# A change to a kernel

A Trainium2 kernel in raw Bass. Each change is traced through the code before it is run; then its result is given, and at the end why.

## The inputs

From the reference program:

~~~python
kernel_name = 'mk_gnn_resnorm_d2_gnn_r64_b9f274'
~~~

The reference program's inputs, by name, type and shape:

~~~text
x: float32 [100000, 128]
src: int32 [25000]
dst: int32 [25000]
edge_attr_3: float32 [25000, 3]
L0_gnn_W1: float32 [128, 131]
L0_gnn_b1: float32 [128]
L0_gnn_W2: float32 [128, 256]
L1_gnn_Wq: float32 [3, 128, 128]
L1_gnn_bq: float32 [3, 128]
L1_gnn_Wk: float32 [3, 128, 128]
L1_gnn_bk: float32 [3, 128]
L1_gnn_Wv: float32 [3, 128, 128]
L1_gnn_bv: float32 [3, 128]
L1_gnn_Ws: float32 [3, 128, 128]
L1_gnn_bs: float32 [3, 128]
~~~

## The kernel

This version passes the check below. Parts that the changes do not touch are left out, as marked.

~~~python
import numpy as np
import concourse.bass as bass
from concourse import mybir
from concourse.alu_op_type import AluOpType as ALU
from contextlib import ExitStack
FP32 = mybir.dt.float32
BF16 = mybir.dt.bfloat16
I32 = mybir.dt.int32
U8 = mybir.dt.uint8
ACT = mybir.ActivationFunctionType
N_NODES, N_EDGES, D = 100000, 25000, 128
P = 128
J = 4
T = P * J
NT = -(-N_EDGES // T)
NC = NT * J
NS = NC * P
HC = NC // 2
LAYERS = 3
DENSE_TILES = -(-N_NODES // T)
UNROLL = 4
FIRST = -UNROLL
SPLIT = 96
SKIP_AT = LAYERS * (D + 1)
LAST_AT = SKIP_AT + LAYERS * D
NBIAS = LAST_AT + D
BIG = 1.0e30
EPS = 1e-5
SKIP = 1.0e6
def iterations_end(last):
    return UNROLL * -(-(NT + last + 1) // UNROLL)
MAP_LAST, SRC_LAST, DST_LAST, A_LAST, B_LAST = 0, 7, 7, 4, 7
A_EVERY = 4
FIRSTM_AT = (1, 3, 5, 7, NT, NT + 1, NT + 3, NT + 5)
DST_NODES_UNTIL = 44
MAP_NODES = FIRST
SRC_NODES = MAP_NODES + iterations_end(MAP_LAST) - FIRST
DST_NODES = SRC_NODES + iterations_end(SRC_LAST) - FIRST
A_NODES = [DST_NODES + DST_NODES_UNTIL - FIRST + l * (iterations_end(A_LAST) - FIRST) // A_EVERY for l in range(LAYERS)]
def gnn_program(nc, x, xsrc_idx, xdst_idx, slot_ids, dst_pad, wT, w1a, w1b, w2a, w2b,
                wqT, wkT, bq, wv, bv, ws, bs, bs_col, out):
    ctx = ExitStack()
    with ctx:
        def sb(name, shape, dt=FP32):
            return ctx.enter_context(nc.sbuf_tensor(name, shape, dt))
        def pb(name, shape=(P, 512), dt=FP32):
            return ctx.enter_context(nc.psum_tensor(name, list(shape), dt))
        def sem(name):
            return ctx.enter_context(nc.semaphore(name))
        U = [nc.dram_tensor(f"u{l}", (2 * NS, D), FP32).ap() for l in range(LAYERS)]
        msg_d = nc.dram_tensor("msg_d", (NS, D), FP32).ap()
        hs_d = nc.dram_tensor("hs_d", (NS, D), FP32).ap()
        skip_d = nc.dram_tensor("skip_d", (NS, D), FP32).ap()
        map_d = nc.dram_tensor("map_d", (N_NODES, 1), FP32).ap()
        found_d = nc.dram_tensor("found_d", (NT, P, J), FP32).ap()
        srcslot_d = nc.dram_tensor("srcslot_d", (NT, P, J), I32).ap()
        scat_d = nc.dram_tensor("scat_d", (NT, P, J), I32).ap()
        ord_d = nc.dram_tensor("ord_d", (1, NS), U8).ap()
        ident = sb("ident", [P, P])
        one = sb("one", [1, P])
        w1a_s, w2a_s, w2b_s = sb("w1a_s", [P, D]), sb("w2a_s", [P, D]), sb("w2b_s", [P, D])
        w1b_s = sb("w1b_s", [4, D])
        ws_s, wv_s = sb("ws_s", [P, LAYERS, D]), sb("wv_s", [P, LAYERS, D])
        a_s = sb("a_s", [P, LAYERS, D + 1])
        bscol_s = sb("bscol_s", [P, LAYERS])
        biases = sb("biases", [SPLIT, NBIAS], BF16)
        parts = sb("parts", [SPLIT, P], BF16)
        ordrow = sb("ordrow", [P, NS], U8)
        firstm = sb("firstm", [P, NS], U8)
        ordcol = sb("ordcol", [P, NC])
        endcol = sb("endcol", [P, NC])
        logit_c = sb("logit_c", [P, NC])
        alpha_c = sb("alpha_c", [P, NC])
        h = [HC, 2, P]
        nb, notstart, last, notlast = sb("nb", h), sb("notstart", h), sb("last", h), sb("notlast", h)
        va, vb, vc, vd = sb("va", h), sb("vb", h), sb("vc", h), sb("vd", h)
        incol = sb("incol", [HC, 2])
        nostart_row, nb_row, nolast_row = sb("nostart_row", [1, NC]), sb("nb_row", [1, NC]), sb("nolast_row", [1, NC])
        crow = sb("crow", [1, NC + 1])
        fixidx = sb("fixidx", [HC, 2], I32)
        fixrow = sb("fixrow", [HC, 2, D])
        ccol = sb("ccol", [HC, 4])
        xr = sb("xr", [P, 4, J, D])
        xT = sb("xT", [P, 2, T])
        yb = sb("yb", [P, 2, J, D])
        x1 = sb("x1", [P, 4, J, D])
        x1T = sb("x1T", [P, 2, T])
        h1T = sb("h1T", [P, 2, T])
        h2T = sb("h2T", [P, 2, T])
        zb = sb("zb", [P, 4, J, D])
        ob = sb("ob", [P, 2, J, D])
        stat = sb("stat", [P, 2, J, 6])
        mv = sb("mv", [P, 2, 2, J, 2])
        rs, ri = sb("rs", [P, 2, J]), sb("ri", [P, 4, 2, J])
        fbias = sb("fbias", [P, 4, J])
        eps_s = sb("eps_s", [P, 1])
        gi = sb("gi", [P, 4, J], I32)
        gm = sb("gm", [P, 4, J], I32)
        slotv = sb("slotv", [P, 4, J])
        er = sb("er", [P, 4, J, D + 1])
        eT = sb("eT", [P, 2, T])
        ey = sb("ey", [P, 4, J, D])
        e1 = sb("e1", [P, 2, J, D])
        e1T = sb("e1T", [P, 2, T])
        g1T = sb("g1T", [P, 2, T])
        g2T = sb("g2T", [P, 2, T])
        rr = sb("rr", [P, 4, J, D])
        r1, r2 = rr[:, 0:2], rr[:, 2:4]
        mrow = sb("mrow", [P, 2, J, D])
        sel = sb("sel", [P, 2, J, P])
        wt = sb("wt", [4, 2, T])
        found = sb("found", [P, 2, J])
        zcol = sb("zcol", [P, 1])
        di, dp, dn, slot_i = sb("di", h, I32), sb("dp", h, I32), sb("dn", h, I32), sb("slot_i", h, I32)
        ordb = sb("ordb", h, U8)
        idx_all = sb("idx_all", [P, NC], I32)
        slot_all = sb("slot_all", [P, NC])
        wqT_s, wkT_s = sb("wqT_s", [P, LAYERS, D]), sb("wkT_s", [P, LAYERS, D + 1])
        bq_s = sb("bq_s", [P, LAYERS])
        minus = ob.rearrange("p a j f -> p (a j f)")[:, 0:800]
        lg = sb("lg", [P, 2, J])
        junk = sb("junk", [P, J, D + 1])
        estat = sb("estat", [P, J, 6])
        emv = sb("emv", [P, 2, J, 2])
        ers, eri, ebias = sb("ers", [P, J]), sb("eri", [P, 2, J]), sb("ebias", [P, 2, J])
        bank = [pb(f"bank{k}") for k in range(8)]
        s_w, s_b, s_seg, s_mapset, s_id, s_iota = (sem(n) for n in ("s_w", "s_b", "s_seg", "s_mapset", "s_id", "s_iota"))
        skip_in = [sem(f"skip_in{k}") for k in range(4)]
        x_in = [sem(f"x_in{k}") for k in range(4)]
        o_out = [sem(f"o_out{k}") for k in range(2)]
        dA, dB, dC, dD, dE, dF = (sem(f"pe_d{n}") for n in "ABCDEF")
        xT_r, x1T_r, h1T_r, h2T_r = (sem(n) for n in ("xT_r", "x1T_r", "h1T_r", "h2T_r"))
        cN = sem("cN")
        sqN, oN = sem("sqN"), sem("oN")
        KN, KT = 6, 4
        Z, Y, X1 = 1, 2, 5
        block = ctx.enter_context(nc.Block())
        def pipeline(eng, step, last, nodes_from=None, every=1, nodes_until=None, back=10):
            end, block = iterations_end(last), UNROLL * every
            def node_at(i):
                if nodes_from is None or i % every or (nodes_until is not None and i >= nodes_until):
                    return None
                return nodes_from + (i - FIRST) // every
            def stages(i):
                edge = [0 <= i - s < NT for s in range(-2, back + 1)]
                n = node_at(i - i % every)
                return edge + [n is not None and 0 <= n - s < DENSE_TILES for s in range(-3, 11)]
            def run(i, known, turn=0):
                n = node_at(known)
                if n is None:
                    node = (0, 0, lambda s: False)
                else:
                    node = (turn * UNROLL + n if known is not i else n, n % UNROLL, lambda s: 0 <= n - s < DENSE_TILES)
                step(i, known % UNROLL, lambda s: 0 <= known - s < NT, node)
            i = FIRST
            while i < end:
                blocks = 0
                while i + block * (blocks + 1) <= end and all(
                        stages(k) == stages(i) for k in range(i + block * blocks, i + block * (blocks + 1))):
                    blocks += 1
                if blocks > 1:
                    with eng.Fori(0, blocks) as r:
                        for k in range(i, i + block):
                            run(r * block + k, k, r)
                    i += block * blocks
                else:
                    for k in range(i, i + UNROLL):
                        run(k, k)
                    i += UNROLL
        def settle(eng):
            eng.sem_inc(s_passed, 1)
        def after(eng, chain, n):
            if not (isinstance(n, int) and n <= 0):
                eng.wait_ge(chain, n)
        def count(base, t, k=1):
            return t * k + (base + k)
        def slot_count(base, t, u, ring, by=16):
            return (t - u) * (by // ring) + (base + by)
        def node_slots(ring, u):
            return 16 * len(range(u, DENSE_TILES, ring))
        def in_slot(ring, u, phases, by=16):
            return by * phases * len(range(u, NT, ring))
        def bias_rows(at, n, copies):
            return biases[:, at:at + n].unsqueeze(1).broadcast_to([SPLIT, copies, n])
        def node_row(t):
            return t * T if not isinstance(t, int) else min(t * T, N_NODES - T)
        def rows_of(a, r0):
            return a[bass.ds(r0, T), :].rearrange("(p j) f -> p j f", p=P)
        def step_at(i, step):
            return i * KN + (step - KN)
        def node_load(sp, i, u, on):
            if on(-2):
                t, k = i + 2, (u + 2) % 4
                if not isinstance(t, int) or t >= 4:
                    sp.wait_ge(cN, step_at(t - 3, Y))
                sp.dma_start(xr[:, k], rows_of(x, node_row(t))).then_inc(x_in[k], 16)
        def node_store(sp, i, u, on):
            if on(9):
                t, k = i - 9, (u - 9) % 2
                sp.wait_ge(oN, count(0, t))
                if isinstance(t, int) and t == DENSE_TILES - 1:
                    sp.wait_ge(o_out[1 - k], node_slots(2, 1 - k))
                sp.dma_start(rows_of(out, node_row(t)), ob[:, k]).then_inc(o_out[k], 16)
        def node_pe(pe, i, u, on):
            if on(0):
                t, k = i, u % 4
                pe.wait_ge(x_in[k], slot_count(0, t, k, 4))
                if on(5):
                    pe.wait_ge(h1T_r, count(0, i - 5))
                elif on(1):
                    pe.wait_ge(xT_r, count(0, i - 1))
                for j in range(J):
                    mm = nc.tensor.transpose(bank[0][:, j * P:(j + 1) * P], xr[:, k, j, :], ident[:, :])
                mm.then_inc(dA, 1)
            if on(6):
                t, k = i - 6, (u - 6) % 2
                pe.wait_ge(h2T_r, count(0, t))
                pe.wait_ge(x1T_r, count(0, min(i - 4, DENSE_TILES - 1) if isinstance(i, int) else i - 4))
                if on(7) and not on(4):
                    pe.wait_ge(cN, step_at(i - 1, Z))
                nc.tensor.matmul(bank[2][:, :].rearrange("p (j f) -> p j f", j=J), parts[:, :],
                                 bias_rows(LAST_AT, D, J), start=True, stop=False)
# ... lines 223 to 226 left out
            if on(1):
                t, k = i - 1, (u - 1) % 2
                pe.wait_ge(xT_r, count(0, t))
                if on(6):
                    pe.wait_ge(h2T_r, count(0, i - 6))
                elif on(2):
                    pe.wait_ge(cN, step_at(i - 1, Y))
                for j in range(J):
                    mm = nc.tensor.matmul(bank[1][:, j * P:(j + 1) * P], xT[:, k, j * P:(j + 1) * P], w2a_s[:, :],
                                          start=True, stop=True)
                mm.then_inc(dB, 1)
            if on(4):
                t, k = i - 4, u % 2
                pe.wait_ge(x1T_r, count(0, t))
                pe.wait_ge(xT_r, count(0, min(i, DENSE_TILES - 1) if isinstance(i, int) else i))
                if on(5) and not on(0):
                    pe.wait_ge(h1T_r, count(0, t - 1))
                nc.tensor.matmul(bank[0][:, :], ws_s[:, 0, :], x1T[:, k, :], start=True, stop=True).then_inc(dD, 1)
            if on(3):
                t, k = i - 3, (u - 3) % 4
                pe.wait_ge(cN, step_at(t + 2, X1))
                if on(6):
                    pe.wait_ge(cN, step_at(i, Z))
                elif on(4):
                    pe.wait_ge(x1T_r, count(0, i - 4))
                for j in range(J):
                    mm = nc.tensor.transpose(bank[2][:, j * P:(j + 1) * P], x1[:, k, j, :], ident[:, :])
                mm.then_inc(dC, 1)
            if on(5):
                t, k = i - 5, (u - 5) % 2
                pe.wait_ge(h1T_r, count(0, t))
                pe.wait_ge(cN, step_at(min(i, DENSE_TILES) if isinstance(i, int) else i, Y))
                if on(6) and not on(1):
                    pe.wait_ge(h2T_r, count(0, t - 1))
                nc.tensor.matmul(bank[1][:, :], ws_s[:, 1, :], h1T[:, k, :], start=True, stop=True).then_inc(dE, 1)
        def node_x(act, i, u, on):
            if on(0):
                t, k = i, u % 2
                act.wait_ge(dA, count(0, t))
                if on(2):
                    act.wait_ge(dB, count(0, t - 2))
                nc.scalar.activation(xT[:, k, :], bank[0][:, :], ACT.Copy).then_inc(xT_r, 1)
        def node_act(act, i, u, on):
            if on(2) or on(7):
                act.wait_ge(cN, step_at(i, 0))
                root(mv[:, (u - 1) % 2, before(on), :, 1], rs[:, before(on)], sqN)
            if on(4):
                t, k = i - 4, u % 2
                act.wait_ge(dD, count(0, t))
                if on(6):
                    act.wait_ge(dE, count(0, t - 2))
                nc.scalar.activation(h1T[:, k, :], bank[0][:, :], ACT.Relu, bias=bscol_s[:, 0:1]).then_inc(h1T_r, 1)
            if on(3):
                t, k = i - 3, (u - 3) % 2
                act.wait_ge(dC, count(0, t))
                if on(5):
                    act.wait_ge(dD, count(0, t - 2))
                nc.scalar.activation(x1T[:, k, :], bank[2][:, :], ACT.Copy).then_inc(x1T_r, 1)
            if on(5):
                t, k = i - 5, (u - 5) % 2
                act.wait_ge(dE, count(0, t))
                if on(7):
                    act.wait_ge(dF, count(0, t - 2))
                nc.scalar.activation(h2T[:, k, :], bank[1][:, :], ACT.Relu, bias=bscol_s[:, 1:2]).then_inc(h2T_r, 1)
        def node_out(act, i, u, on):
            if on(8):
                t, k = i - 8, u % 2
                act.wait_ge(cN, step_at(i - 1, 5))
                if on(10):
                    act.wait_ge(o_out[k], slot_count(0, t - 2, k, 2))
                for j in range(J):
                    op = nc.scalar.activation(ob[:, k, j, :], zb[:, u % 4, j, :], ACT.Identity,
                                              scale=ri[:, u % 4, 0, j:j + 1], bias=fbias[:, u % 4, j:j + 1])
                op.then_inc(oN, 1)
        def passed(dve, chain, at):
            after(dve, chain, at)
            dve.sem_inc(chain, 1)
        def sums(dve, rows, chain, at):
            after(dve, chain, at)
            for src, st in rows:
                for j in range(J):
                    op = nc.vector.bn_stats(st[:, j, :], src[:, j, :])
            op.then_inc(chain, 1)
        def means(dve, rows, chain, at):
            dve.wait_ge(chain, at)
            settle(dve)
            for st, m in rows:
                for j in range(J):
                    op = nc.vector.bn_aggr(m[:, j, :], st[:, j, :])
            op.then_inc(chain, 1)
        def root(variance, r, done):
            nc.scalar.activation(r, variance, ACT.Sqrt, bias=eps_s[:, 0:1]).then_inc(done, 1)
        def minus_mean(out, m, inv):
            return nc.vector.scalar_tensor_tensor(out, m[:, :, 0], -1.0, inv, ALU.mult, ALU.mult)
        def before(on):
            return slice(0 if on(7) else 1, 2 if on(2) else 1)
        def has_sums(on):
            return on(1) or on(6)
        def had_sums(on):
            return on(2) or on(7)
        def node_zy(dve, i, u, on):
            if not (has_sums(on) or had_sums(on)):
                return
            at = step_at(i, 0)
            after(dve, cN, at - 1)
            if on(6):
                dve.wait_ge(dF, count(0, i - 6))
                if on(10):
                    dve.wait_ge(oN, count(0, i - 10))
                nc.vector.tensor_tensor(zb[:, (u - 6) % 4], bank[2][:, :].rearrange("p (j f) -> p j f", j=J),
                                        x1[:, (u - 6) % 4], ALU.add).then_inc(cN, 1)
            else:
                passed(dve, cN, at)
            if on(1):
                dve.wait_ge(dB, count(0, i - 1))
                nc.vector.scalar_tensor_tensor(yb[:, (u - 1) % 2], bank[1][:, :].rearrange("p (j f) -> p j f", j=J), 0.0,
                                               xr[:, (u - 1) % 4], ALU.max, ALU.add).then_inc(cN, 1)
            else:
                passed(dve, cN, at + 1)
        def node_inv(dve, i, u, on):
            at = step_at(i, 0)
            if had_sums(on):
                dve.wait_ge(sqN, count(0, i - 2))
                nc.vector.reciprocal(ri[:, (u - 7) % 4, before(on)], rs[:, before(on)]).then_inc(cN, 1)
            elif has_sums(on):
                passed(dve, cN, at + 2)
        def node_sums(dve, i, u, on):
            at = step_at(i, 0)
            if has_sums(on):
                sums(dve, [(zb[:, (u - 6) % 4], stat[:, 0])] * on(6) + [(yb[:, (u - 1) % 2], stat[:, 1])] * on(1), cN, at + 2)
            elif had_sums(on):
                passed(dve, cN, at + 3)
        def node_norm(dve, i, u, on):
            at, r = step_at(i, 0), (u - 1) % 2
            if had_sums(on):
                dve.wait_ge(cN, at + 3)
                if on(7):
                    op = minus_mean(fbias[:, (u - 7) % 4], mv[:, r, 0], ri[:, (u - 7) % 4, 0])
                if on(2):
                    for j in range(J):
                        op = nc.vector.tensor_scalar(x1[:, (u - 2) % 4, j, :], yb[:, u % 2, j, :], mv[:, r, 1, j, 0:1],
                                                     ri[:, (u - 7) % 4, 1, j:j + 1], ALU.subtract, ALU.mult)
                op.then_inc(cN, 1)
            elif has_sums(on):
                passed(dve, cN, at + 4)
        def node_means(dve, i, u, on):
            at, r = step_at(i, 0), u % 2
            if has_sums(on):
                means(dve, [(stat[:, 0], mv[:, r, 0])] * on(6) + [(stat[:, 1], mv[:, r, 1])] * on(1), cN, at + 4)
            elif had_sums(on):
                passed(dve, cN, at + 5)
        def edge_inv(dve, s, k, i, u, on, chain, at, roots):
            if on(s + 1):
                dve.wait_ge(e_sq, count(roots, i - s - 1))
                nc.vector.reciprocal(eri[:, (u - s - 1) % 2], ers[:, :]).then_inc(chain, 1)
            elif on(s):
                passed(dve, chain, at + k)
        def edge_sums(dve, s, k, i, u, on, chain, at, src):
            if on(s):
                sums(dve, [(src, estat)], chain, at + k)
            elif on(s + 1):
                passed(dve, chain, at + k + 1)
        def edge_means(dve, s, k, i, u, on, chain, at):
            if on(s):
                means(dve, [(estat, emv[:, (u - s) % 2])], chain, at + k + 2)
            elif on(s + 1):
                passed(dve, chain, at + k + 3)
        def edge_minus_mean(dve, s, k, i, u, on, chain, at):
            r = (u - s - 1) % 2
            if on(s + 1):
                dve.wait_ge(chain, at + k + 1)
                minus_mean(ebias[:, r], emv[:, r], eri[:, r]).then_inc(chain, 1)
            elif on(s):
                passed(dve, chain, at + k + 2)
        def edge_rows(a, t, base=0):
            return a[bass.ds(t * T + base, T), :].rearrange("(j p) f -> p j f", p=P)
        i_in = [sem(f"i_in{k}") for k in range(4)]
        m_out = [sem(f"m_out{k}") for k in range(4)]
        g_in = [sem(f"g_in{k}") for k in range(4)]
        f_in = [sem(f"f_in{k}") for k in range(2)]
        f_out = [sem(f"f_out{k}") for k in range(2)]
        w_in = [sem(f"w_in{k}") for k in range(2)]
        S_out = [[sem(f"S_out{n}{k}") for k in range(2)] for n in range(4)]
        s_e, s_a, s_v = ([sem(f"S_{w}{n}") for n in range(m)] for w, m in (("pe", 8), ("act", 7), ("dve", 1)))
        ti_in = [sem(f"ti_in{k}") for k in range(4)]
        tg_in = [sem(f"tg_in{k}") for k in range(4)]
        rows_in = [sem(f"rows_in{k}") for k in range(4)]
        t_out = [sem(f"t_out{k}") for k in range(2)]
        t_e, t_v = ([sem(f"T_{w}{n}") for n in range(3)] for w in ("pe", "dve"))
        t_a = sem("t_a")
        ai_in = [sem(f"ai_in{k}") for k in range(4)]
        ag_in = [sem(f"ag_in{k}") for k in range(4)]
        ah_out = [sem(f"ah_out{k}") for k in range(4)]
        as_out = [sem(f"as_out{k}") for k in range(2)]
        a_e, a_v = ([sem(f"A_{w}{n}") for n in range(m)] for w, m in (("pe", 3), ("dve", 2)))
        a_a = sem("a_a")
        b_out = [sem(f"b_out{k}") for k in range(2)]
        b_e, b_v = ([sem(f"B_{w}{n}") for n in range(m)] for w, m in (("pe", 2), ("dve", 3)))
        b_a = sem("b_a")
        bi_in = [sem(f"bi_in{k}") for k in range(4)]
        s_tail, s_row, s_crow, s_col, s_chain = (sem(n) for n in ("s_tail", "s_row", "s_crow", "s_col", "s_chain"))
        s_lt, s_exp, s_al, s_at, s_arg = (sem(n) for n in ("s_lt", "s_exp", "s_al", "s_at", "s_arg"))
        s_p0, s_p1, s_p2, s_ordout, s_ordin, s_scout = (sem(n) for n in ("s_p0", "s_p1", "s_p2", "s_ordout", "s_ordin", "s_scout"))
        s_prep, s_fixi, s_fixg, s_fixw, s_fd, s_fc, s_fo, s_wt = (sem(n) for n in (
            "s_prep", "s_fixi", "s_fixg", "s_fixw", "s_fd", "s_fc", "s_fo", "s_wt"))
        s_fin = [sem(f"s_fin{k}") for k in range(2)]
        s_vl = sem("s_vl")
        s_passed = sem("s_passed")
        e_sq = sem("e_sq")
        e_o = sem("e_o")
        a_k = sem("a_k")
        def chunk_rows(v):
            return v.rearrange("p (j f) -> p j f", j=J)
        def wait_all(eng, pairs):
            for s, n in pairs:
                eng.wait_ge(s, n)
        node_end = [(o_out[k], node_slots(2, k)) for k in range(2)]
        prep_end = [(s_w, 160), (s_p0, 2), (s_ordin, 16), (s_scout, 16), (s_mapset, 16)]
        map_end = [(m_out[k], in_slot(4, k, 1, 64)) for k in range(4)]
        src_end = [(q[k], in_slot(2, k, 1)) for q in S_out for k in range(2)] + [(s_prep, len(FIRSTM_AT))]
        dst_end = [(q[k], in_slot(2, k, 1)) for q in (t_out, f_out) for k in range(2)]
        def nodes_seen(l):
            if l == LAYERS - 1:
                return node_end
            n = A_NODES[l + 1] - 1
            return [(xT_r, n + 1), (x1T_r, n - 2), (h1T_r, n - 3), (h2T_r, n - 4), (oN, n - 7), (cN, step_at(n, KN))]
        def a_end(l):
            return ([(ah_out[k], in_slot(4, k, l + 1)) for k in range(4)]
                    + [(as_out[k], in_slot(2, k, l + 1)) for k in range(2)]
                    + [(a_v[0], 5 * NT * (l + 1))] + nodes_seen(l))
        def b_end(l):
            return ([(b_out[k], in_slot(2, k, l + 1)) for k in range(2)] + [(b_v[1], 4 * NT * (l + 1))]
                    if l < LAYERS - 1 else [])
        def select(t, k, weight, done, chunks=range(J)):
            for j in chunks:
                cols = bass.ds(t * T + j * P, P)
                c = bass.ds(t * J + j, 1)
                if weight is None:
                    op = nc.vector.tensor_scalar(sel[:, k, j, :], ordrow[:, cols], ordcol[:, c], None, ALU.is_equal)
                else:
                    op = nc.vector.tensor_scalar(sel[:, k, j, :], ordrow[:, cols], ordcol[:, c], weight[:, c],
                                                 ALU.is_equal, ALU.mult)
            if j == J - 1:
                op.then_inc(done, 1)
        def carry(dve, t, k, j, ps, chain, at):
            after(dve, chain, at + j)
            before = g1T[:, k, j * P - 1:j * P] if j else g1T[:, 1 - k, T - 1:T]
            if isinstance(t, int) and t == 0 and j == 0:
                before = zcol[:, :]
            nc.vector.scalar_tensor_tensor(g1T[:, k, j * P:(j + 1) * P], firstm[:, bass.ds(t * T + j * P, P)],
                                           before, ps[:, j * P:(j + 1) * P], ALU.mult, ALU.add).then_inc(chain, 1)
        def over_chunks_dve(dve, q, kind, a, b, o):
            rev = kind == "back"
            ops = (ALU.add, ALU.max) if kind == "max" else (ALU.mult, ALU.add)
            first = -BIG if kind == "max" else 0.0
            coef = {"max": nb_row, "add": nostart_row, "back": nolast_row}[kind]
            def within(initial):
                for k in range(2):
                    w = slice(None, None, -1) if rev else slice(None)
                    op = nc.vector.tensor_tensor_scan(o[:, k, w], a[:, k, w], b[:, k, w],
                                                      incol[:, k:k + 1] if initial is None else initial, *ops)
                return op
            within(first).then_inc(s_tail, 1)
            nc.vector.memset(crow[:, NC:NC + 1] if rev else crow[:, 0:1], first).then_inc(s_chain, 1)
            dve.wait_ge(s_row, q + 1)
            ends = bank[6][0:1, 0:NC]
            if rev:
                nc.vector.tensor_tensor_scan(crow[:, NC - 1::-1], coef[:, ::-1], ends[:, ::-1], first, *ops).then_inc(s_crow, 1)
            else:
                nc.vector.tensor_tensor_scan(crow[:, 1:NC + 1], coef[:, :], ends, first, *ops).then_inc(s_crow, 1)
            dve.wait_ge(s_col, q + 1)
            nc.vector.tensor_copy(incol[:, :], bank[7][0:HC, 0:2]).then_inc(s_chain, 1)
            dve.wait_ge(s_chain, 3 * q + 2)
            within(None).then_inc(s_chain, 1)
            dve.wait_ge(s_chain, 3 * q + 3)
        def over_chunks_pe(pe, q, kind, o):
            rev = kind == "back"
            pe.wait_ge(s_tail, q + 1)
            if q:
                pe.wait_ge(s_crow, q)
            e = 0 if rev else P - 1
            for k in range(2):
                mm = nc.tensor.matmul(bank[6][0:1, k * HC:(k + 1) * HC], o[:, k, e:e + 1], ident[0:HC, 0:HC],
                                      start=True, stop=True)
            mm.then_inc(s_row, 1)
            pe.wait_ge(s_crow, q + 1)
            pe.wait_ge(s_chain, 3 * q + 1)
            f = 1 if rev else 0
            for k in range(2):
                mm = nc.tensor.matmul(bank[7][0:HC, k:k + 1], crow[0:1, f + k * HC:f + (k + 1) * HC], one[0:1, 0:1],
                                      start=True, stop=True)
            mm.then_inc(s_col, 1)
        def ends_view(shift):
            return bass.AP(dst_pad.tensor, shift, [[P, HC], [HC * P, 2], [1, P]])
        bias_raw = sel.rearrange("p a j e -> p (a j e)")[0:SPLIT, 0:NBIAS]
        bias_rest = rr.rearrange("p a j e -> p (a j e)")[0:SPLIT, 0:NBIAS]
        bq_wide = x1[:, 0].rearrange("p j f -> p (j f)")[:, 0:LAYERS * SPLIT]
        @block.sync
        def _(sp):
            for a, b in ((w1a_s, w1a), (w1b_s, w1b), (w2a_s, w2a), (w2b_s, w2b)):
                sp.dma_start(a[:, :], b).then_inc(s_w, 16)
            for a, b in ((ws_s, ws), (wv_s, wv), (wqT_s, wqT), (wkT_s, wkT)):
                sp.dma_start(a[:, :, :], b).then_inc(s_w, 16)
            sp.dma_start(bq_s[:, :], bq).then_inc(s_w, 16)
            sp.dma_start(bscol_s[:, :], bs_col).then_inc(s_w, 16)
            for a, shift in ((dp, 0), (di, 1), (dn, 2)):
                sp.dma_start(a[:, :, :], ends_view(shift)).then_inc(s_seg, 16)
            sp.dma_start(slot_all[:, :].rearrange("p (t j) -> p t j", j=J),
                         slot_ids.rearrange("t p j -> p t j")).then_inc(s_seg, 16)
            sp.dma_start(bias_raw[:, SKIP_AT:LAST_AT], bass.AP(bs.tensor, 0, [[0, SPLIT], [1, LAYERS * D]])).then_inc(s_b, 16)
            sp.dma_start(bias_rest[:, 0:LAYERS * D], bass.AP(bv.tensor, 0, [[0, SPLIT], [1, LAYERS * D]])).then_inc(s_b, 16)
            sp.wait_ge(s_p0, 1)
            sp.dma_start(map_d.rearrange("(p n) o -> p (n o)", p=125), minus[0:125, :]).then_inc(s_mapset, 16)
            sp.wait_ge(s_p1, 1)
            sp.dma_start(bass.AP(ord_d.tensor, 0, [[P, HC], [HC * P, 2], [1, P]]), ordb[:, :, :]).then_inc(s_ordout, 16)
            sp.wait_ge(s_ordout, 16)
            sp.dma_start(ordrow[:, :], bass.AP(ord_d.tensor, 0, [[0, P], [1, NS]])).then_inc(s_ordin, 16)
            sp.wait_ge(s_p2, 1)
            sp.dma_start(scat_d.rearrange("t p j -> p t j"),
                         idx_all[:, :].rearrange("p (t j) -> p t j", j=J)).then_inc(s_scout, 16)
            wait_all(sp, prep_end)
            def map_step(i, u, on, node):
                node_load(sp, *node)
                if on(-2):
                    t, k = i + 2, (u + 2) % 4
                    if not isinstance(t, int) or t >= 4:
                        sp.wait_ge(m_out[k], slot_count(0, t - 4, k, 4, 64))
                        settle(sp)
                    sp.dma_start(gi[:, k, :], scat_d[bass.ds(t, 1)].rearrange("o p j -> p (o j)")).then_inc(i_in[k], 16)
                    sp.dma_start(slotv[:, k, :], slot_ids[bass.ds(t, 1)].rearrange("o p j -> p (o j)")).then_inc(i_in[k], 16)
                node_store(sp, *node)
            pipeline(sp, map_step, MAP_LAST, MAP_NODES)
            wait_all(sp, map_end)
            def src_step(i, u, on, node):
                node_load(sp, *node)
                if on(-2):
                    t, k = i + 2, (u + 2) % 4
                    if not isinstance(t, int) or t >= 4:
                        sp.wait_ge(g_in[k], slot_count(0, t - 4, k, 4, 64))
                        settle(sp)
                    sp.dma_start(gi[:, k, :], xsrc_idx[bass.ds(t, 1)].rearrange("o p j -> p (o j)")).then_inc(
                        i_in[k], 16)
                if on(0):
                    t, k = i, u % 2
                    if on(2):
                        sp.wait_ge(s_e[1], count(0, t - 2))
                        settle(sp)
                    sp.dma_start(wt[:, k, :], wT[:, bass.ds(t * T, T)]).then_inc(w_in[k], 16)
                if on(2):
                    t, k = i - 2, u % 2
                    sp.wait_ge(s_a[1], count(0, t))
                    settle(sp)
                    sp.dma_start(edge_rows(msg_d, t), mrow[:, k]).then_inc(S_out[0][k], 16)
                if on(3):
                    t, k = i - 3, (u - 3) % 2
                    sp.wait_ge(s_v[0], (i - 2) * 5 + 4)
                    settle(sp)
                    sp.dma_start(edge_rows(U[0], t, NS), e1[:, k]).then_inc(S_out[1][k], 16)
                if on(6):
                    t, k = i - 6, u % 2
                    sp.wait_ge(s_a[4], count(0, t))
                    settle(sp)
                    sp.dma_start(edge_rows(U[1], t, NS), r1[:, k]).then_inc(S_out[2][k], 16)
                if on(7):
                    t, k = i - 7, (u - 7) % 2
                    sp.wait_ge(s_a[6], count(0, t))
                    settle(sp)
                    sp.dma_start(edge_rows(U[2], t, NS), r2[:, k]).then_inc(S_out[3][k], 16)
                node_store(sp, *node)
            pipeline(sp, src_step, SRC_LAST, SRC_NODES)
            wait_all(sp, src_end)
            def dst_step(i, u, on, node):
                node_load(sp, *node)
                if on(-2):
                    t, k = i + 2, (u + 2) % 4
                    if not isinstance(t, int) or t >= 4:
                        sp.wait_ge(tg_in[k], slot_count(0, t - 4, k, 4, 128))
                        settle(sp)
                    sp.dma_start(gi[:, k, :], xdst_idx[bass.ds(t, 1)].rearrange("o p j -> p (o j)")).then_inc(
                        ti_in[k], 16)
                    sp.dma_start(gm[:, k, :], xsrc_idx[bass.ds(t, 1)].rearrange("o p j -> p (o j)")).then_inc(
                        ti_in[k], 16)
                    if not isinstance(t, int) or t >= 4:
                        sp.wait_ge(t_e[1], count(0, t - 4))
                        settle(sp)
                    sp.dma_start(rr[:, k], edge_rows(msg_d, t)).then_inc(rows_in[k], 16)
                if on(2):
                    t, k, k4 = i - 2, u % 2, (u - 2) % 4
                    sp.wait_ge(tg_in[k4], slot_count(0, t, k4, 4, 128))
                    settle(sp)
                    sp.dma_start(found_d[bass.ds(t, 1)].rearrange("o p j -> p (o j)"), found[:, k, :]).then_inc(
                        f_out[k], 16)
                if on(7):
                    t, k = i - 7, (u - 7) % 2
                    sp.wait_ge(e_o, count(0, t))
                    settle(sp)
                    sp.dma_start(edge_rows(U[0], t), e1[:, k]).then_inc(t_out[k], 16)
                node_store(sp, *node)
            pipeline(sp, dst_step, DST_LAST, DST_NODES, nodes_until=DST_NODES_UNTIL)
            wait_all(sp, dst_end)
            sp.dma_start(logit_c[:, :].rearrange("p (t j) -> p t j", j=J), found_d.rearrange("t p j -> p t j")).then_inc(s_fd, 16)
            sp.wait_ge(s_fc, 3)
            sp.dma_start(srcslot_d.rearrange("t p j -> p t j"),
                         idx_all[:, :].rearrange("p (t j) -> p t j", j=J)).then_inc(s_fo, 16)
            sp.wait_ge(s_fo, 16)
            def fix(l):
                sp.wait_ge(s_fixg, 32 * (l + 1))
                for k in range(2):
                    sp.dma_start(bass.AP(U[l].tensor, (k * HC * P + P - 1) * D, [[P * D, HC], [1, D]]),
                                 fixrow[:, k, :]).then_inc(s_fixw, 16)
                sp.wait_ge(s_fixw, 32 * (l + 1))
            for l in range(LAYERS):
                fix(l)
                def a_step(i, u, on, node, l=l):
# ... lines 641 to 669 left out
                    node_store(sp, *node)
                pipeline(sp, a_step, A_LAST, A_NODES[l], A_EVERY, back=6)
                wait_all(sp, a_end(l))
                def b_step(i, u, on, node, l=l):
# ... lines 674 to 696 left out
        def _(gp):
# ... lines 698 to 707 left out
            def map_step(i, u, on, node):
                if on(-1):
                    t, k = i + 1, (u + 1) % 4
                    gp.wait_ge(i_in[k], slot_count(0, t, k, 4, 32))
                    settle(gp)
                    for j in range(J):
                        gp.indirect_dma_start(map_d, bass.IndirectOffsetOnAxis(gi[:, k, j:j + 1], 0), slotv[:, k, j:j + 1],
                                              None, bounds_check=N_NODES - 1, oob_is_err=False).then_inc(m_out[k], 16)
# ... lines 716 to 734 left out
            def dst_step(i, u, on, node):
                if on(1):
# ... lines 737 to 745 left out
                    for j in range(J):
                        gp.indirect_dma_start(er[:, k, j, 0:D], None, x, bass.IndirectOffsetOnAxis(gi[:, k, j:j + 1], 0)
                                              ).then_inc(tg_in[k], 16)
                        gp.indirect_dma_start(found[:, k2, j:j + 1], None, map_d,
                                              bass.IndirectOffsetOnAxis(gm[:, k, j:j + 1], 0)).then_inc(tg_in[k], 16)
            pipeline(gp, dst_step, DST_LAST, DST_NODES, nodes_until=DST_NODES_UNTIL)
            wait_all(gp, dst_end)
            gp.wait_ge(s_fo, 16)
            for l in range(LAYERS):
# ... lines 755 to 758 left out
                def a_step(i, u, on, node, l=l):
                    if on(0):
                        t, k = i, u % 4
                        gp.wait_ge(ai_in[k], slot_count(in_slot(4, k, l), t, k, 4))
                        if not isinstance(t, int) or t >= 4:
                            gp.wait_ge(a_v[0], count(l * NT * 5, t - 4, 5))
                            gp.wait_ge(ah_out[k], slot_count(in_slot(4, k, l), t - 4, k, 4))
                            settle(gp)
                        for j in range(J):
                            gp.indirect_dma_start(er[:, k, j, 0:D], None, U[l],
                                                  bass.IndirectOffsetOnAxis(gi[:, k, j:j + 1], 0)).then_inc(ag_in[k], 16)
                pipeline(gp, a_step, A_LAST, A_NODES[l], A_EVERY, back=6)
                wait_all(gp, a_end(l))
                if l < LAYERS - 1:
                    wait_all(gp, b_end(l))
            def out_step(i, u, on, node):
                if on(7):
                    t, k = i - 7, (u - 7) % 4
                    k2 = (u - 7) % 2
                    gp.wait_ge(bi_in[k], slot_count(0, t, k, 4))
                    gp.wait_ge(e_o, count(NT, t))
                    settle(gp)
                    for j in range(J):
                        gp.indirect_dma_start(out, bass.IndirectOffsetOnAxis(gi[:, k, j:j + 1], 0), e1[:, k2, j, :],
                                              None, bounds_check=N_NODES - 1, oob_is_err=False).then_inc(s_fin[k2], 16)
# ... lines 784 to 786 left out
        def _(pe):
# ... lines 788 to 810 left out
            def src_step(i, u, on, node):
# ... lines 812 to 857 left out
                if on(5):
                    t, k = i - 5, (u - 5) % 2
                    pe.wait_ge(s_a[3], count(0, t))
                    pe.wait_ge(s_a[0], count(0, min(i, NT - 1) if isinstance(i, int) else i))
                    if on(6) and not on(0):
                        pe.wait_ge(s_a[4], count(0, t - 1))
                    for j in range(J):
                        mm = nc.tensor.transpose(bank[3][:, j * P:(j + 1) * P], g1T[:, k, j * P:(j + 1) * P], ident[:, :])
                    mm.then_inc(s_e[5], 1)
                    pe.wait_ge(s_a[1], count(0, min(i - 1, NT - 1) if isinstance(i, int) else i - 1))
                    if on(6) and not on(1):
                        pe.wait_ge(s_a[5], count(0, t - 1))
                    nc.tensor.matmul(bank[4][:, :], ws_s[:, 1, :], g1T[:, k, :], start=True, stop=True).then_inc(s_e[6], 1)
                if on(6):
                    t, k = i - 6, u % 2
                    pe.wait_ge(s_a[5], count(0, t))
                    pe.wait_ge(s_v[0], (min(i - 1, NT - 1) if isinstance(i, int) else i - 1) * 5 + 1)
                    if on(7) and not on(1):
                        pe.wait_ge(s_a[6], count(0, t - 1))
# ... lines 877 to 881 left out
            def dst_step(i, u, on, node):
# ... lines 883 to 901 left out
                if on(3):
# ... lines 903 to 911 left out
                    mm.then_inc(t_e[2], 1)
            pipeline(pe, dst_step, DST_LAST, DST_NODES, nodes_until=DST_NODES_UNTIL)
            wait_all(pe, dst_end)
            for l in range(LAYERS):
                b0 = l * NT
                def a_step(i, u, on, node, l=l, b0=b0):
# ... lines 918 to 928 left out
                    if on(2):
# ... lines 930 to 948 left out
                        mm.then_inc(a_e[2], 1)
                pipeline(pe, a_step, A_LAST, A_NODES[l], A_EVERY, back=6)
                wait_all(pe, a_end(l))
                for k in range(2):
# ... lines 953 to 991 left out
        def _(act):
            def edge_out(k, y):
                for j in range(J):
                    op = nc.scalar.activation(e1[:, k, j, :], y[:, j, :], ACT.Identity,
                                              scale=eri[:, k, j:j + 1], bias=ebias[:, k, j:j + 1])
                op.then_inc(e_o, 1)
            wait_all(act, prep_end)
            def map_step(i, u, on, node):
                node_x(act, *node)
                node_act(act, *node)
                node_out(act, *node)
# ... lines 1003 to 1052 left out
            def dst_step(i, u, on, node):
# ... lines 1054 to 1065 left out
                if on(6):
# ... lines 1067 to 1070 left out
                    edge_out(k, ey[:, (u - 6) % 4])
            pipeline(act, dst_step, DST_LAST, DST_NODES, nodes_until=DST_NODES_UNTIL)
            wait_all(act, dst_end)
            for l in range(LAYERS):
                b0 = l * NT
                def a_step(i, u, on, node, l=l, b0=b0):
# ... lines 1077 to 1090 left out
                    node_out(act, *node)
                pipeline(act, a_step, A_LAST, A_NODES[l], A_EVERY, back=6)
                wait_all(act, a_end(l))
                act.wait_ge(s_arg, l + 1)
                nc.scalar.activation(va[:, :, :], va[:, :, :], ACT.Exp).then_inc(s_exp, 1)
                def b_step(i, u, on, node, l=l, b0=b0):
                    if on(4):
                        t, k = i - 4, u % 2
                        act.wait_ge(b_e[1], count(b0, t))
                        if on(6):
                            act.wait_ge(b_out[k], slot_count(in_slot(2, k, l), t - 2, k, 2))
                        nc.scalar.activation(e1[:, k], chunk_rows(bank[2 + u % 4][:, :]), ACT.Relu).then_inc(b_a, 1)
# ... lines 1103 to 1124 left out
        def _(dve):
            steps = [1]
            def link(op):
                steps[0] += 1
                op.then_inc(s_vl, 1)
                dve.wait_ge(s_vl, steps[0])
# ... lines 1131 to 1187 left out
            def map_step(i, u, on, node):
                for part in (node_zy, node_inv, node_sums, node_norm, node_means):
                    part(dve, *node)
# ... lines 1191 to 1223 left out
            def dst_step(i, u, on, node):
                chain, at = t_v[2], (i - 4) * 5
                def add_carry(j):
                    if on(2):
                        carry(dve, i - 2, u % 2, j, bank[4 + 2 * (u % 2)], t_v[1], (i - 2) * 4)
# ... lines 1229 to 1256 left out
                edge_means(dve, 4, 1, i, u, on, chain, at)
            pipeline(dve, dst_step, DST_LAST, DST_NODES, nodes_until=DST_NODES_UNTIL)
            wait_all(dve, dst_end)
            dve.wait_ge(s_fd, 16)
# ... lines 1261 to 1266 left out
            for l in range(LAYERS):
                b0 = l * NT
                def a_step(i, u, on, node, l=l, b0=b0):
# ... lines 1270 to 1292 left out
                    if l == LAYERS - 1 and on(3):
# ... lines 1294 to 1297 left out
                        nc.vector.tensor_tensor(mrow[:, k], chunk_rows(bank[6][:, :]), ey[:, k4], ALU.add).then_inc(a_k, 1)
                pipeline(dve, a_step, A_LAST, A_NODES[l], A_EVERY, back=6)
                wait_all(dve, a_end(l))
                dve.wait_ge(s_lt, l + 1)
# ... lines 1302 to 1319 left out
                    def add_carry(j):
                        if on(2):
                            carry(dve, i - 2, u % 2, j, bank[u % 2], b_v[1], (i - 2) * 4 + b0 * 4)
# ... lines 1323 to 1339 left out
def kernel(**inputs):
# ... lines 1341 to 1346 left out
    def tiles(v):
        return _np.ascontiguousarray(v.reshape(NT, J, P).transpose(0, 2, 1))
    src, dst = get["src"], get["dst"]
    fill = _np.zeros(pad, _np.int32)
# ... lines 1351 to 1374 left out
    for name, a in arrays.items():
        a = _np.ascontiguousarray(a)
        given[f"in_{name}"] = a
        args[name] = nc.dram_tensor(f"in_{name}", a.shape, _mybir.dt.from_np(a.dtype), kind="ExternalInput").ap()
    args["out"] = nc.dram_tensor("out_rows", (N_NODES, D), _mybir.dt.float32, kind="ExternalOutput").ap()
    gnn_program(nc, **args)
    return _run(nc, [given], core_ids=[0]).results[0]["out_rows"]
~~~

## The check

Each version is built for the chip and then run in the instruction-level simulator with its race detector on. The run must end, and the outputs must be finite and agree with the reference within bounds. A version can fail by a data race, a semaphore race, a deadlock, NaN or inf, wrong values, a read of memory that it has not written, or a refusal by the build. The simulator fills memory that was never written with NaN and refuses most reads of bytes that still belong to an earlier tile. The race detector takes semaphore waits and drains, with what follows from them, as order. Queue order serves between TensorE's matmuls and transposes, except in the row-tile case below; on another engine it does not order a compute instruction's write after an earlier compute instruction's read, whatever the distance. It also counts as data races, when nothing orders them, two engines on one PSUM bank and 32-partition quadrant, reads included; two matmuls from different row tiles of one tiling mode into one bank and quadrant; and two Pool instructions in which different Q7 cores both read or both write the same 16 partitions, the cores being counted from each operand's start partition. A wait on an engine's compute instruction covers its earlier compute instructions. Most reads of SBUF or PSUM bytes last written under another tensor's name are refused, padding included.

## Change 1, to the kernel above

~~~diff
--- before.py
+++ after.py
@@ -32,7 +32,7 @@
 MAP_LAST, SRC_LAST, DST_LAST, A_LAST, B_LAST = 0, 7, 7, 4, 7
 A_EVERY = 4
 FIRSTM_AT = (1, 3, 5, 7, NT, NT + 1, NT + 3, NT + 5)
-DST_NODES_UNTIL = 44
+DST_NODES_UNTIL = 52
 MAP_NODES = FIRST
 SRC_NODES = MAP_NODES + iterations_end(MAP_LAST) - FIRST
 DST_NODES = SRC_NODES + iterations_end(SRC_LAST) - FIRST
~~~

### Trace

1. The diff has one hunk, `DST_NODES_UNTIL = 44` to `52`. It alters how many dst iterations carry a node step, and through `A_NODES` the first node number of each A layer. It touches node banks 0, 1 and 2, rings `xr`, `yb`, `x1`, `zb` and `ob`, semaphores `xT_r`, `x1T_r`, `h1T_r`, `h2T_r`, `oN` and `cN`, and the thresholds in `nodes_seen`. No shape or allocation changes.

2. Constants. T = 512, so NT = 49 and DENSE_TILES = 196. `iterations_end` gives 52 for last 0, 60 for last 7 and 56 for last 4. MAP_NODES = -4, SRC_NODES = -4+52+4 = 52, DST_NODES = 52+60+4 = 116. Before, A_NODES[0] = 116+44+4 = 164 and the step per layer is 60//4 = 15, giving 164, 179, 194. After: 172, 187, 202.

3. Is the node numbering still contiguous? In dst, `node_at(i)` = 116+(i+4) for i = -4..51, giving 116..171. Layer 0 takes i = -4, 0, ..., 52, giving 172..186. Layer 1 gives 187..201 and layer 2 gives 202..216. No number is skipped or repeated. The last store is tile 195 at n = 204, by `if on(9)`, which lies in layer 2.

4. Do ring slots keep their phase? Each start moved by 8, a multiple of 4: 172%4 = 0, 187%4 = 3, 202%4 = 2, as 164, 179 and 194 had. Inside `Fori`, `turn * UNROLL + n` still adds 4 per turn of 16 iterations. The cut at 52 falls on a block edge, since blocks start at -4+4m. The slots are consistent.

5. Do the eight new dst iterations, i = 44..51, upset the node chain? Their nodes are 164..171, where `0 <= n - s < 196` holds for every s from -3 to 10, so each node takes its steady branches. For example, the `node_pe` wait before bank 0 is `h1T_r` at `count(0, i-5)`, 160 for n = 164, reached by node 163. Edge predicates turn off from i = 47 (`on(-2)`), and `stages` differs there, so these blocks are unrolled with separate predicates for nodes and edges. The printed node waits use only node semaphores. `dst_step` is partly left out, so its hidden edge banks are not judged.

6. Layer 0's end wait: `n = A_NODES[l + 1] - 1` = 186. It asks xT_r 187, x1T_r 184, h1T_r 183, h2T_r 182, oN 179 and cN = 186*6 = 1116. `node_x` at n = 186 handles t = 186 and brings xT_r to 187. `node_act` with `on(3)` handles t = 183, giving x1T_r 184; `on(4)` gives h1T_r 183; `on(5)` gives h2T_r 182; `node_out` with `on(8)` gives oN 179. All thresholds are reached exactly.

7. Layer 1's end wait: n = A_NODES[2]-1 = 201. The list becomes `(xT_r, n + 1)` = 202, x1T_r 199, h1T_r 198, h2T_r 197, oN 194 and cN 1206. Can xT_r reach 202? The increment is `nc.scalar.activation(xT[:, k, :], bank[0][:, :], ACT.Copy).then_inc(xT_r, 1)` under `if on(0)`, with `on` = `0 <= n - s < DENSE_TILES`. It fires for n = 0..195 only, so xT_r stops at 196. Nodes 196..201 add nothing.

8. Does anything clamp the threshold or supply the missing counts? `nodes_seen` returns `node_end` only for l == LAYERS - 1, so l = 1 takes the raw formula with no `min`. Elsewhere `min(i, DENSE_TILES - 1)` clamps this semaphore, which agrees with one count per tile and a ceiling of 196. x1T_r, h1T_r and h2T_r likewise end at 196, below 199, 198 and 197. With the old constant n was 193, asking 194, 191, 190 and 189, all below 196.

9. Are the other two members reachable? cN: `has_sums or had_sums` holds up to n = 202 (`on(7)`: 202-7 = 195), with six counts per step starting at n = 1, so after node 201 it is 1206. oN at node 201 stands at 194. These close. The block is at xT_r.

10. Who waits? `wait_all(sp, a_end(l))`, and the same call in gp, pe, act and dve, stands directly after each A pipeline. All five queues stop there at l = 1, `act` included, the only printed issuer of xT_r. Layer 2's nodes, behind those waits, begin at 202, where `on(0)` is false, so they could not lift it either.

11. Weighing. The dst tail and layer 0 close on their printed waits, and `node_at` and the slots stay consistent. The layer 1 end wait asks 202 of a semaphore whose ceiling is 196, on every schedule and on every engine. The forecast is that the run reaches the end of layer 1's A pipeline and hangs there.

Verdict before the run: it deadlocks (chance of passing: 2 in 100).

### Result

The version deadlocked.

~~~text
DeadlockException: Deadlock detected!
simulate(): machine quiescent with 5 timeline(s) still parked — deadlock:
  The program has branches, so an instruction said to be still to come may never run.
  Core 0: SP is stuck at I-3367 (EventSemaphore, just before kernel.py:681): xT_r (Sem122) is 196 and must be >= 202. Everything found on this core that adds to it has run; ACT I-21361 (Activation, kernel.py:268) is the last in program order.
  Core 0: PL is stuck at I-7436 (EventSemaphore): xT_r (Sem122) is 196 and must be >= 202. Everything found on this core that adds to it has run; ACT I-21361 (Activation, kernel.py:268) is the last in program order.
  Core 0: ACT is stuck at I-21609 (EventSemaphore, just before kernel.py:1095): xT_r (Sem122) is 196 and must be >= 202. Everything found on this core that adds to it has run; ACT I-21361 (Activation, kernel.py:268) is the last in program order.
  Core 0: PE is stuck at I-15994 (EventSemaphore, just before kernel.py:953): xT_r (Sem122) is 196 and must be >= 202. Everything found on this core that adds to it has run; ACT I-21361 (Activation, kernel.py:268) is the last in program order.
  Core 0: DVE is stuck at I-30299 (EventSemaphore, just before kernel.py:1303): xT_r (Sem122) is 196 and must be >= 202. Everything found on this core that adds to it has run; ACT I-21361 (Activation, kernel.py:268) is the last in program order.
~~~

## Trying a fix

Steps 7 and 8 found it: all five queues park at `xT_r` 196 against 202, step 7's `n + 1` for n = 201. By step 8, `x1T_r`, `h1T_r` and `h2T_r` need the same cap at DENSE_TILES; step 9 clears `oN` and `cN`.

~~~diff
--- before.py
+++ after.py
@@ -450,5 +450,6 @@
                 return node_end
             n = A_NODES[l + 1] - 1
-            return [(xT_r, n + 1), (x1T_r, n - 2), (h1T_r, n - 3), (h2T_r, n - 4), (oN, n - 7), (cN, step_at(n, KN))]
+            return [(xT_r, min(n + 1, DENSE_TILES)), (x1T_r, min(n - 2, DENSE_TILES)), (h1T_r, min(n - 3, DENSE_TILES)),
+                    (h2T_r, min(n - 4, DENSE_TILES)), (oN, n - 7), (cN, step_at(n, KN))]
         def a_end(l):
             return ([(ah_out[k], in_slot(4, k, l + 1)) for k in range(4)]
~~~

Layer 1 then asks 196 of each capped semaphore, their full totals, with `oN` 194 and `cN` 1206, both reached at node 201. The `cN` wait covers the last read of bank 2, so B layer 1 may reuse the node banks. Layer 0's numbers stay. The risk is a race in the eight added dst iterations, whose edge lines are partly left out, or a later fault that the hang hid. Passing is likely. Chance of passing: 88 in 100.

The patched version passed the check.

The pass confirms that the caps on `xT_r`, `x1T_r`, `h1T_r` and `h2T_r` together remove the hang. Neither risk named before the run showed in the check; the patched version was not run on a chip. The change adds no dst iterations: it gives a node step to eight that were already there, i = 44..51. It cures the fault and gives up no part of the change. `oN` and `cN` stay uncapped: `DST_NODES_UNTIL = 56` would make n 205 and ask 198 and 1230, above their ceilings of 196 and 1212.

## Why change 1 failed

The rule comes from the code: a wait above the sum of every increment its semaphore can receive never ends, whatever the schedule. A cap at `DENSE_TILES` is right because a finished stage has no more counts to give, and its last count still covers its last tile. The passing 44 was protected because its largest capped-stage wait was 194.

A chip would hang as well. The Trainium skill's page on debugging hangs lists unsatisfiable semaphore waits as a cause (not run).

The trace in hindsight. The forecast was right. Steps 7 and 8 decided it, and both hold: the failing run printed the threshold and the ceiling that they had derived. Step 10 correctly placed all five queues at that wait. The recount agrees with the layer 0 thresholds of step 6 and with `cN` and `oN` in step 9.

Step 5 left the hidden edge banks of `dst_step` unjudged. The patched version keeps the node steps in all eight of those iterations and passed, so the check found no fault in them.

To carry over. When a constant shifts how pipeline steps are spread over phases, recompute every phase-end wait derived from it and compare each threshold with the total increments its semaphore can ever receive. A formula such as `n + 1` with no cap holds only while the threshold stays within that total.
